# A change to a kernel

A Trainium2 kernel in raw Bass. Each change is traced through the code before it is run; then its result is given, and at the end why.

## The inputs

The reference program's inputs, by name, type and shape:

~~~text
x: float32 [6250, 256]
src: int32 [106250]
dst: int32 [106250]
L0_gnn_W: float32 [256, 256]
L0_gnn_a_src: float32 [4, 64]
L0_gnn_a_dst: float32 [4, 64]
L0_ffn_Wr: float32 [256, 8]
L0_ffn_br: float32 [8]
L0_ffn_W1: float32 [8, 256, 512]
L0_ffn_b1: float32 [8, 512]
L0_ffn_W2: float32 [8, 512, 256]
L0_ffn_b2: float32 [8, 256]
L0_ffn_gamma: float32 [256]
L0_ffn_beta: float32 [256]
L1_gnn_W_in: float32 [256, 256]
L1_gnn_b_in: float32 [256]
L1_gnn_W_agg: float32 [3, 256, 256]
L1_gnn_W_self: float32 [3, 256, 256]
L1_gnn_b_hid: float32 [3, 256]
L1_gnn_W_out: float32 [256, 256]
L1_gnn_b_out: float32 [256]
L1_ffn_W_gat: float32 [256, 16]
L1_ffn_att_src: float32 [4, 4]
L1_ffn_att_dst: float32 [4, 4]
L1_ffn_b_gat: float32 [16]
L1_ffn_ln_gamma: float32 [16]
L1_ffn_ln_beta: float32 [16]
L1_ffn_W1: float32 [4, 256, 512]
L1_ffn_b1: float32 [4, 512]
L1_ffn_W2: float32 [4, 512, 256]
L1_ffn_b2: float32 [4, 256]
L1_ffn_edge_index: int32 [2, 131072]
~~~

## The kernel

This version passes the check below. Parts that the changes do not touch are left out, as marked.

~~~python
from contextlib import ExitStack
import numpy as np
import concourse.bass as bass
from concourse import mybir
ALU = mybir.AluOpType
ACT = mybir.ActivationFunctionType
AX = mybir.AxisListType
F32 = mybir.dt.float32
BF16 = mybir.dt.bfloat16
I32 = mybir.dt.int32
U8 = mybir.dt.uint8
P = 128
N = 6250
D = 256
EB = -(-N // P)
NB = EB + 1
# ... lines 17 to 24 left out
QRT = 4
RING = 4 * QRT
# ... lines 27 to 44 left out
def build_program(nc, A, out, consts, flips, where):
    with ExitStack() as ctx:
        def sb(name, shape, dt=F32):
            return ctx.enter_context(nc.sbuf_tensor(name, shape, dt))
        def sem(name):
            return ctx.enter_context(nc.semaphore(name))
# ... lines 51 to 55 left out
        IDENT, ONES, IOTA, PCOL = con("ident"), con("ones"), con("iota"), con("pcol")
        X = sb("X", [P, NB, D])
# ... lines 58 to 62 left out
        Hv = ar(H0, NB * D).rearrange("p (b d) -> p b d", d=D)
        Sv = ar(S0, 2 * GRP * P).rearrange("p (h t n) -> p h t n", h=2, t=GRP)
        Qv = ar(S0, RING * P).rearrange("p (h t n) -> p h t n", h=4, t=QRT)
# ... lines 66 to 75 left out
        loops_ready = sem("loops_ready")
        PSUM = ctx.enter_context(nc.psum_tensor("PSUM", [P, 8 * 512], F32))
        PB = [PSUM[:, 512 * i:512 * (i + 1)] for i in range(8)]
# ... lines 79 to 87 left out
        met = sem("met")
        asked, answered = sem("asked"), sem("answered")
        loaded = sem("loaded")
        sp_go = sem("sp_go")
        pool_go, pool_done = sem("pool_go"), sem("pool_done")
# ... lines 93 to 97 left out
        def pairs_of(eng, n, body, start=0):
# ... lines 99 to 103 left out
        sp_key = sem("sp_key")
        key_room = sem("key_room")
# ... lines 106 to 122 left out
        def sort_vector(dve, g):
# ... lines 124 to 147 left out
            def step(s):
                nonlocal cur
                v = bufs[cur].rearrange("p (n two s) -> p n two s", two=2, s=s)
                w = bufs[1 - cur].rearrange("p (n two s) -> p n two s", two=2, s=s)
                exchange(v[:, :, 0, :], v[:, :, 1, :], w[:, :, 0, :], w[:, :, 1, :])
                cur = 1 - cur
# ... lines 154 to 207 left out
        turned = {g: [] for g in range(3)}
# ... lines 209 to 222 left out
        rows_ready = sem("rows_ready")
        keys_kept = sem("keys_kept")
        raw_in = sem("raw_in")
        rows_before = [sum(G["tq"] for G in GRAPHS[:g]) for g in range(3)]
        raw_free = sem("raw_free")
        keep_done = sem("keep_done")
# ... lines 229 to 307 left out
        def count_tensor(pe, g):
# ... lines 309 to 316 left out
            pe.matmul(PB[2][:, 0:NB], ONES[0:EB, :], diagonal, start=True, stop=True).then_inc(answered, 1)
# ... lines 318 to 333 left out
        def tiles_vector(dve, g):
            tq = GRAPHS[g]["tq"]
            L = tq * P
# ... lines 337 to 368 left out
        def tiles_sync(sp, g):
            tq = GRAPHS[g]["tq"]
            L = tq * P
# ... lines 372 to 377 left out
        def graph_loads(g):
            L = GRAPHS[g]["tq"] * P
# ... lines 380 to 383 left out
        root = sem("root")
# ... lines 385 to 388 left out
        root_go = sem("root_go")
# ... lines 390 to 415 left out
        class Dense:
            def __init__(self, name, chunks, weight, n):
                self.chunks, self.weight, self.n = chunks, weight, n
                self.rows_in, self.turned, self.cols_in, self.multiplied, self.taken = (
                    sem(f"{name}_{x}") for x in ("rows_in", "turned", "cols_in", "multiplied", "taken"))
            def each(self, eng, body):
                for j in range(2):
                    body(j, j, True, False)
                with eng.Fori(1, NB // 2 - 1) as i:
                    for j in range(2):
                        body(2 * i + j, j, False, False)
                for j in range(2):
                    body(NB - 2 + j, j, False, True)
            def vector(self, dve, produce, take):
                def body(b, j, first, last):
                    if not last:
                        dve.wait_ge(self.turned, b + 1)
                        dve.wait_ge(self.turned, 1)
                        produce(dve, IN[:, j, :], b + 2)
                        dve.drain().then_inc(self.rows_in, 1)
                    dve.wait_ge(self.multiplied, b + 1)
                    dve.wait_ge(self.multiplied, 1)
                    take(dve, PB[2 + j], b)
                    dve.drain().then_inc(self.taken, 1)
                for j in range(2):
                    produce(dve, IN[:, j, :], j)
                    dve.drain().then_inc(self.rows_in, 1)
                self.each(dve, body)
            def scalar(self, act):
                def body(b, j, first, last):
                    act.wait_ge(self.turned, b + 1)
                    act.wait_ge(self.turned, 1)
                    if not first:
                        act.wait_ge(self.multiplied, b - 1)
                        act.wait_ge(self.multiplied, 1)
                    act.copy(XT[:, j, 0:P * self.chunks], PB[j][:, 0:P * self.chunks]).then_inc(self.cols_in, 1)
                self.each(act, body)
            def tensor(self, pe):
                def turn(b, j, first):
                    pe.wait_ge(self.rows_in, b + 1)
                    pe.wait_ge(self.rows_in, 1)
                    if not first:
                        pe.wait_ge(self.cols_in, b - 1)
                        pe.wait_ge(self.cols_in, 1)
                    for k in range(self.chunks):
                        t = pe.transpose(PB[j][:, k * P:(k + 1) * P], IN[:, j, k * P:(k + 1) * P], IDENT)
                    t.then_inc(self.turned, 1)
                def body(b, j, first, last):
                    if not (last and j == 1):
                        turn(b + 1, 1 - j, first and j == 0)
                    pe.wait_ge(self.cols_in, b + 1)
                    pe.wait_ge(self.cols_in, 1)
                    if not first:
                        pe.wait_ge(self.taken, b - 1)
                        pe.wait_ge(self.taken, 1)
                    for k in range(self.chunks):
                        m = pe.matmul(PB[2 + j][:, 0:self.n], XT[:, j, k * P:(k + 1) * P], self.weight(k),
                                      start=(k == 0), stop=(k == self.chunks - 1))
                    m.then_inc(self.multiplied, 1)
                turn(0, 0, True)
                self.each(pe, body)
        def quarters_of(eng, n, body):
            for h in range(4):
                body(0, h, True)
            with eng.Fori(1, n) as i:
                for h in range(4):
                    body(i, h, False)
        landed = [sem(f"landed{h}") for h in range(4)]
        told = sem("told")
        rounds = [0]
        class Gather:
            def __init__(self, name, g, table, width, pitch):
                self.steps = GRAPHS[g]["t"] // RING
                self.table, self.width = table, width
                self.ring = ar(GR0, RING * pitch).rearrange("p (h t w) -> p h t w", h=4, t=QRT)
                self.before = rounds[0]
                rounds[0] += self.steps
            def tell(self, act, i, h, first, used=None):
                if not first:
                    act.wait_ge(landed[h], 16 * QRT * (i + self.before))
                    act.wait_ge(landed[h], 16 * QRT * (self.before + 1))
                    if used:
                        used(i, h)
                act.copy(IDX[:, h, :], srce_i[:, bass.ds((4 * i + h) * QRT, QRT)])
                act.drain().then_inc(told, 1)
            def fetch(self, pool, i, h):
# ... lines 502 to 504 left out
                for j in range(QRT):
                    pool.indirect_dma_start(self.ring[:, h, j, 0:self.width], None, self.table,
                                            bass.IndirectOffsetOnAxis(IDX[:, h, j:j + 1], 0)).then_inc(landed[h], 16)
        class Kept(Gather):
            def pool(self, pool):
                quarters_of(pool, self.steps, lambda i, h, first: self.fetch(pool, i, h))
            def scalar(self, act, to):
                def used(i, h):
                    act.copy(to(4 * i + h - 4), self.ring[:, h, :, 0:self.width])
                quarters_of(act, self.steps, lambda i, h, first: self.tell(act, i, h, first, used))
                for h in range(4):
                    act.wait_ge(landed[h], 16 * QRT * (self.steps + self.before))
                    used(self.steps, h)
        class KeptBySync(Gather):
            def __init__(self, *args):
                super().__init__(*args)
                self.served = [sem(f"served{h}") for h in range(4)]
            def pool(self, pool):
                def body(i, h, first):
                    pool.wait_ge(self.served[h], 32 * i + 16)
                    if not isinstance(i, int):
                        pool.nop(nofuse=True)
                    for j in range(QRT):
                        pool.indirect_dma_start(self.ring[:, h, j, 0:self.width], None, self.table,
                                                bass.IndirectOffsetOnAxis(IDX[:, h, j:j + 1], 0)).then_inc(landed[h], 16)
                quarters_of(pool, self.steps, body)
            def sync(self, sp, to):
                def body(i, h, first):
                    if not first:
                        sp.wait_ge(landed[h], 16 * QRT * (i + self.before))
                        sp.wait_ge(landed[h], 16 * QRT * (self.before + 1))
                        sp.dma_start(to(4 * i + h - 4), self.ring[:, h, :, :].rearrange("p t w -> p (t w)")).then_inc(self.served[h], 16)
                    sp.dma_start(IDX[:, h, :], srce_i[:, bass.ds((4 * i + h) * QRT, QRT)]).then_inc(self.served[h], 16)
                quarters_of(sp, self.steps, body)
                for h in range(4):
                    sp.wait_ge(landed[h], 16 * QRT * (self.steps + self.before))
                    sp.dma_start(to(4 * self.steps + h - 4), self.ring[:, h, :, :].rearrange("p t w -> p (t w)")).then_inc(self.served[h], 16)
            def all_kept(self, dve):
                for h in range(4):
                    dve.wait_ge(self.served[h], 32 * self.steps)
        IOTAB = ar(GR0 + 1700, 64).bitcast(BF16)
        BT4 = BT[:, :].bitcast(I32)
        def blocks_of(eng, g, size):
            blocks = []
            for k in range(size // 4):
# ... lines 550 to 557 stand in the diff
                self.prepared, self.multiplied, self.added = (
                    sem(f"{name}_{x}") for x in ("prepared", "multiplied", "added"))
                self.columns = sem(f"{name}_columns") if weights else None
            def pool(self, pool):
                def body(i, h, first):
                    if not first:
                        pool.wait_ge(self.multiplied, QRT * (4 * i + h - 3))
                        pool.wait_ge(self.multiplied, 1)
                    self.gather.fetch(pool, i, h)
                quarters_of(pool, self.steps, body)
# ... lines 568 to 575 stand in the diff
                    act.wait_ge(landed[h], 16 * QRT * (self.gather.before + 1))
                    act.copy(self.gather.ring[:, h, :, D:D + 4], self.weights(4 * i + h)).then_inc(self.columns, 1)
                for h in range(4):
                    body(0, h, True)
                with act.Fori(1, self.steps) as i:
                    for h in range(4):
                        column(i - 1, h)
                        body(i, h, False)
                for h in range(4):
                    column(self.steps - 1, h)
            def prepare(self, dve, i, h, j):
                g = 4 * i + h
                dve.tensor_scalar(Qv[:, h, j, :], IOTA, RELE[:, bass.ds(g * QRT + j, 1)], None, ALU.is_equal).then_inc(self.prepared, 1)
                if self.weights is not None:
                    if j == 0:
                        dve.wait_ge(landed[h], 16 * QRT * (i + 1 + self.gather.before))
                        dve.wait_ge(landed[h], 16 * QRT * (self.gather.before + 1))
                    v = self.gather.ring[:, h, j, 0:D].rearrange("p (h d) -> p h d", h=4)
                    w = self.weights(g)[:, j, :].rearrange("p (h o) -> p h o", o=1).to_broadcast([P, 4, D // 4])
                    dve.tensor_tensor(v, v, w, ALU.mult).then_inc(self.prepared, 1)
            def vector(self, dve):
                def step(i, h, first, last):
                    g = 4 * i + h
                    blocks = blocks_of(dve, g, QRT)
                    ahead = (i, h + 1) if h < 3 else (i + 1, 0)
                    for j in range(QRT):
                        if not (last and h == 3):
                            self.prepare(dve, *ahead, j)
                        dve.wait_ge(self.multiplied, QRT * g + j + 1)
                        dve.wait_ge(self.multiplied, 1)
                        if not (first and h == 0 and j == 0):
                            dve.wait_ge(self.added, QRT * g + j)
                            dve.wait_ge(self.added, 1)
                        acc = ar(ACC0, NB * ACCW)[:, bass.ds(blocks[j] * ACCW, self.width)]
# ... lines 610 to 615 stand in the diff
                    for h in range(4):
                        step(i, h, False, False)
                for h in range(4):
                    step(self.steps - 1, h, False, True)
                dve.drain()
            def tensor(self, pe):
                def body(i, h, first):
                    pe.wait_ge(landed[h], 16 * QRT * (i + 1 + self.gather.before))
                    pe.wait_ge(landed[h], 16 * QRT * (self.gather.before + 1))
                    if self.weights is not None:
                        pe.wait_ge(self.columns, 4 * i + h + 1)
                        pe.wait_ge(self.columns, 1)
                    for j in range(QRT):
                        tile = QRT * (4 * i + h) + j
                        pe.wait_ge(self.prepared, self.ready_by_tile * (tile + 1))
                        pe.wait_ge(self.prepared, 1)
                        if not first or h >= 2:
                            pe.wait_ge(self.added, tile - 2 * QRT + 1)
# ... lines 634 to 640 stand in the diff
                self.g, self.t = g, GRAPHS[g]["t"]
                self.steps = self.t // (2 * GRP)
                self.rows, self.width, self.blocks, self.same = rows, width, blocks, same
                self.prepared, self.multiplied, self.kept, self.split, self.rest, self.bt_in = (
                    sem(f"{name}_{x}") for x in ("prepared", "multiplied", "kept", "split", "rest", "bt_in"))
                n = GRP * width
                self.left = room[:, 0:2 * n].rearrange("p (h n) -> p h n", h=2)
                self.parts = room[:, 2 * n:5 * n].bitcast(BF16).rearrange("p (h t k w) -> p h t k w", h=2, t=GRP, k=3)
                self.S = marks.bitcast(BF16).rearrange("p (h t n) -> p h t n", h=2, t=GRP)
            def vector(self, dve):
                def body(i, h, first):
                    g = 2 * i + h
                    if not first:
                        dve.wait_ge(self.multiplied, g - 1)
                        dve.wait_ge(self.multiplied, 1)
# ... lines 656 to 669 left out
                pairs_of(dve, self.steps, body)
            def add_tiles(self, dve, tiles, out):
# ... lines 672 to 674 left out
                dve.wait_ge(self.kept, 2 * self.steps)
                dve.drain()
                for c in range(self.width):
# ... lines 678 to 681 left out
                with dve.Fori(0, EB) as b:
                    tile = dve.value_load(LAST[0:1, bass.ds(b, 1)], min_val=0, max_val=self.t - 1)
                    dve.tensor_copy(out[:, bass.ds(b * self.width, self.width)], flat[:, bass.ds(tile * self.width, self.width)])
                dve.memset(out[:, EB * self.width:NB * self.width], 0.0)
                dve.drain()
            def scalar(self, act):
                row = btD[self.g].rearrange("p (o q) -> o (p q)", o=1).to_broadcast([P, GRAPHS[self.g]["tq"] * P])
                act.dma_start(self.blocks, row).then_inc(self.bt_in, 16)
                def keep(g, h):
                    act.wait_ge(self.multiplied, g + 1)
                    act.wait_ge(self.multiplied, 1)
                    act.nop(nofuse=True)
                    act.copy(self.rows(g), PB[h][:, 0:GRP * self.width]).then_inc(self.kept, 1)
                def body(i, h, first):
                    g = 2 * i + h
                    left = self.left[:, h, :].rearrange("p (t w) -> p t w", t=GRP)
                    rows = self.rows(g).rearrange("p (t w) -> p t w", t=GRP)
                    act.copy(self.parts[:, h, :, 0, :], rows).then_inc(self.split, 1)
                    for k in (1, 2):
                        act.wait_ge(self.rest, 2 * g + k)
                        act.wait_ge(self.rest, 1)
                        act.copy(self.parts[:, h, :, k, :], left).then_inc(self.split, 1)
                    if not (first and h == 0):
                        keep(g - 1, 1 - h)
                pairs_of(act, self.steps, body)
                keep(2 * self.steps - 1, 1)
            def tensor(self, pe):
                def body(i, h, first):
# ... lines 710 to 721 left out
                    m.then_inc(self.multiplied, 1)
                pairs_of(pe, self.steps, body)
        class Spread:
            def __init__(self, name, g, rel, marks, edt, room, rounds):
                self.g, self.t = g, GRAPHS[g]["t"]
                self.steps = self.t // (2 * GRP)
                self.rounds = list(zip(rounds, rounds[1:]))
                self.rel_in = [sem(f"{name}_rel_in{h}") for h in (0, 1)]
                self.marked, self.multiplied, self.kept, self.bt_in = (
                    sem(f"{name}_{x}") for x in ("marked", "multiplied", "kept", "bt_in"))
                self.REL = rel.bitcast(BF16).rearrange("p (h c) -> p h c", h=2)
                self.S = marks.bitcast(BF16).rearrange("p (h t n) -> p h t n", h=2, t=GRP)
                self.edt = edt.bitcast(BF16)
                self.bt = room[0:EB, 0:288].bitcast(U8)
                self.hot = room[0:EB, 288:384].bitcast(BF16)
                self.parts = room[0:EB, 384:1152].bitcast(BF16).rearrange("p (k n) -> p k n", k=3)
                self.left = edt[0:EB, 0:512]
# ... lines 739 to 741 left out
            def loads(self, eng):
                row = btD[self.g].rearrange("p (o q) -> o (p q)", o=1).to_broadcast([EB, GRAPHS[self.g]["tq"] * P])
                eng.dma_start(self.bt[:, 0:GRAPHS[self.g]["tq"] * P], row).then_inc(self.bt_in, 16)
                def body(i, h, first):
                    if not first:
                        eng.wait_ge(self.marked, 2 * i + h - 1)
                        eng.wait_ge(self.marked, 1)
                    n = GRP * P
                    eng.dma_start(self.REL[:, h, :], relD[self.g][0:1, bass.ds((2 * i + h) * n, n)].to_broadcast([P, n])
                                  ).then_inc(self.rel_in[h], 16)
                pairs_of(eng, self.steps, body)
            def vector(self, dve, ed):
# ... lines 754 to 764 left out
                def keep(g, h):
                    dve.wait_ge(self.multiplied, g + 1)
                    dve.wait_ge(self.multiplied, 1)
# ... lines 768 to 781 left out
                    def body(i, h, first):
                        dve.wait_ge(self.rel_in[h], 16 * (i + 1))
                        dve.wait_ge(self.rel_in[h], 16)
                        dve.tensor_scalar(self.S[:, h, :, :].rearrange("p t n -> p (t n)"), self.REL[:, h, :], PCOL, None,
                                          ALU.is_equal).then_inc(self.marked, 1)
                        if not (isinstance(i, int) and h == 0):
                            keep(2 * i + h - 1, 1 - h)
# ... lines 789 to 791 left out
            def tensor(self, pe):
# ... lines 793 to 796 left out
                for start, end in self.rounds:
# ... lines 798 to 805 left out
                    def body(i, h, first):
                        g = 2 * i + h
                        pe.wait_ge(self.marked, g + 1)
                        pe.wait_ge(self.marked, 1)
                        if not first:
                            pe.wait_ge(self.kept, g - 1)
                            pe.wait_ge(self.kept, 1)
                        for j in range(GRP):
                            m = pe.matmul(PB[h][:, 12 * j:12 * j + 12], self.S[:, h, j, :],
                                          self.edt[:, bass.ds(((g - 2 * start) * GRP + j) * 12, 12)], start=True, stop=True)
                        m.then_inc(self.multiplied, 1)
                    pairs_of(pe, end, body, start)
        edge_tmp = ARENA[0:4, S0 + 800:S0 + 800 + P]
        laid_out = sem("laid_out")
        edge4 = sb("edge4", [P, 16])
        row4 = ARENA[0:4, S0:S0 + 6 * P]
        exp_go, exp_done = sem("exp_go"), sem("exp_done")
        class Weights:
            def __init__(self, g, es, ed, te, dst, pen):
                G = GRAPHS[g]
                self.g, self.tq, self.t = g, G["tq"], G["t"]
                self.L = self.tq * P
                self.es, self.ed, self.dst, self.pen = es, ed, dst, pen
                self.te = te.rearrange("p (h l) -> p h l", h=4)
# ... lines 830 to 833 left out
            def carry(self, dve, back):
# ... lines 835 to 838 left out
                first, last, val = row4[:, 0:P], row4[:, P:2 * P], row4[:, 2 * P:3 * P]
# ... lines 840 to 859 left out
                turn = slice(None, None, -1) if back else slice(None)
# ... lines 861 to 865 left out
            def scan(self, dve, back, first):
                L = self.L
# ... lines 868 to 872 left out
            def vector(self, dve):
                tq, L, T = self.tq, self.L, self.t
# ... lines 875 to 907 left out
            def carry_tensor(self, pe):
# ... lines 909 to 913 left out
                pe.transpose(PB[3][:, 0:4], row4[:, 5 * P:6 * P], IDENT[0:4, 0:4]).then_inc(answered, 1)
# ... lines 915 to 929 left out
        class Experts:
            def __init__(self, name, n, weights_at, bias, fxt, fht, xin):
                self.n = n
                self.rows_in, self.turned, self.cols_in, self.hidden, self.curved, self.mixed, self.added = (
                    sem(f"{name}_{x}") for x in ("rows_in", "turned", "cols_in", "hidden", "curved", "mixed", "added"))
                self.w1 = [ar(a, 1024).rearrange("p (k f) -> p k f", k=2) for a in weights_at]
                self.w2 = [ar(a + 1024, 1024).rearrange("p (f d) -> p f d", f=4) for a in weights_at]
                self.b1 = [bias[:, 4 * e:4 * e + 4] for e in range(n)]
                self.FXT = fxt.rearrange("p (k n) -> p k n", k=2)
                self.FHT = fht.rearrange("p (a f n) -> p a f n", a=2, f=4)
                self.XIN = xin.rearrange("p (j d) -> p j d", j=2)
            def each(self, eng, body):
                body(0, True, False)
                with eng.Fori(1, NB // 2 - 1) as i:
                    body(i, False, False)
                body(NB // 2 - 1, False, True)
            def turn(self, pe, i):
                pe.wait_ge(self.rows_in, i + 1)
                pe.wait_ge(self.rows_in, 1)
                for j in range(2):
                    for k in range(2):
                        t = pe.transpose(PB[0][:, k * 256 + j * P:k * 256 + (j + 1) * P], self.XIN[:, j, k * P:(k + 1) * P], IDENT)
                t.then_inc(self.turned, 1)
            def tensor(self, pe):
# ... lines 954 to 961 left out
                def body(i, first, last):
# ... lines 963 to 965 left out
                    for e in range(n):
# ... lines 967 to 972 left out
                        if not (first and e < 2):
                            pe.wait_ge(self.added, i * n + e - 1)
                            pe.wait_ge(self.added, 1)
# ... lines 976 to 982 left out
            def scalar(self, act, behind=None):
                n = self.n
                def columns(i):
                    act.wait_ge(self.turned, i + 1)
                    act.wait_ge(self.turned, 1)
                    act.copy(self.FXT[:, :, :].rearrange("p k n -> p (k n)"), PB[0][:, :]).then_inc(self.cols_in, 1)
# ... lines 989 to 1006 left out
            def vector(self, dve, rows, take):
                n = self.n
                def put(i):
                    rows(i)
                    dve.drain().then_inc(self.rows_in, 1)
                def body(i, first, last):
                    for e in range(n):
                        if e == n - 1 and not last:
                            dve.wait_ge(self.turned, i + 1)
                            dve.wait_ge(self.turned, 1)
                            put(i + 1)
                        dve.wait_ge(self.mixed, i * n + e + 1)
                        dve.wait_ge(self.mixed, 1)
                        take(i, e, PB[5 + e % 2], first)
# ... lines 1021 to 1075 left out
        def extend(dve, w, n, att, heads, tmp, to):
            dve.tensor_tensor(tmp, w, att, ALU.mult)
            dve.drain()
            dve.tensor_reduce(to, tmp.rearrange("p (h d) -> p h d", h=heads), AX.X, ALU.add)
            dve.drain()
        def block(V, b):
            return V[:, bass.ds(b, 1), :].rearrange("p a d -> p (a d)")
# ... lines 1083 to 1085 left out
        loads, load_sem, load_total = {}, {}, {}
        def define_load(name, pairs, behind=None):
            loads[name] = pairs
            load_sem[name] = load_sem[behind] if behind else sem(f"load_{name}")
            load_total[name] = 16 * len(pairs) + (load_total[behind] if behind else 0)
        def load(sp, name):
            for dst, src in loads[name]:
                sp.dma_start(dst, src, allow_slow_non_contiguous=True).then_inc(load_sem[name], 16)
# ... lines 1094 to 1097 left out
        last = N - (EB - 1) * P
# ... lines 1099 to 1103 left out
        define_load("x_end", [(X[0:last, EB - 1, :], A["x"][(EB - 1) * P:N, :])])
        for g in range(3):
            define_load(f"graph{g}", graph_loads(g), f"graph{g - 1}" if g else None)
        BIASR = sb("BIASR", [P, D])
        sage_w = lambda m: ar(WS0 + 512 * m, 512).rearrange("p (k n) -> p k n", k=2)
        mats = [A["L1_gnn_W_in"]] + [A[f"L1_gnn_W_{x}"][l] for l in range(3) for x in ("agg", "self")] + [A["L1_gnn_W_out"]]
        define_load("sage", [(sage_w(m), rows_by_chunk(a)) for m, a in enumerate(mats)])
        biases = [A["L1_gnn_b_in"]] + [A["L1_gnn_b_hid"][l] for l in range(3)] + [A["L1_gnn_b_out"]]
        for m, a in enumerate(biases):
            define_load(f"bias{m}", [(BIASR[:, :], row(a))], f"bias{m - 1}" if m else None)
# ... lines 1114 to 1126 left out
        zeroed = sem("zeroed")
        es_kept = sem("es_kept")
        chosen = sem("chosen")
        chosen_in = sem("chosen_in")
        stored = sem("stored")
        weighted = sem("weighted")
        finished = sem("finished")
        def chunk_stores(sp, table, V, width, taken, s, base):
            for c in range(5):
                sp.wait_ge(taken, 10 * (c + 1))
                dst = table[10 * c * P:10 * (c + 1) * P, :].rearrange("(b p) d -> p b d", p=P)
                sp.dma_start(dst, V[:, 10 * c:10 * (c + 1), 0:width]).then_inc(s, 16)
            sp.wait_ge(s, base + 80)
        first = Dense("project", 2, lambda k: WX[:, k, :], D + 8)
        es_gather = Kept("es", 0, esD, 4, 4)
        spread0 = Spread("spread0", 0, ar(GR0 + 1024, 1024), ar(S0, 1024), ar(ACC0, GRAPHS[0]["t"] * 6), ar(ACC0 + 5400, 1152), (0, 55))
        ES0, ED0, TE0 = (ar(H0 + k * 3584, 3584) for k in range(3))
        weights0 = Weights(0, ES0.rearrange("p (t h) -> p t h", h=4), ED0.rearrange("p (t h) -> p t h", h=4),
                           TE0, DSTS[0], ar(ACC0 + 10000, 900))
        hp_gather = Gather("hp", 0, tabD, D, ACCW)
        def edge_weights(g):
            return ES0[:, bass.ds(g * QRT * 4, QRT * 4)].rearrange("p (t h) -> p t h", h=4)
        sums0 = Sums("sums0", hp_gather, ACCW, edge_weights)
        W12 = ar(W0 + 10830, 2)
        experts0 = Experts("experts0", 2, (W0, W0 + 2048), ar(W0 + 8192, 8), ar(GR0, 512), ar(GR0 + 512, 2048), ar(GR0 + 2560, 512))
# ... lines 1152 to 1159 stand in the diff
        G1 = ar(ACC0, 1152 * 20).rearrange("p (t n) -> p t n", n=20)
        ED2, TE2 = ar(24192, 4608), ar(28800, 4608)
        g1_gather = KeptBySync("g1", 2, t20D, 20, 20)
        spread2 = Spread("spread2", 2, ar(28800, 1024), ar(S0, 1024), ar(30216, 36 * 2 * GRP * 6), ar(23040, 1152), (0, 36, 71))
        weights2 = Weights(2, G1[:, :, 16:20], ED2.rearrange("p (t h) -> p t h", h=4), TE2, DSTS[2], SRCE[:, :])
        ACC2 = ar(24192, NB * 20)
        sums2 = NarrowSums("sums2", 2, lambda g: ar(ACC0, 1152 * 20)[:, bass.ds(g * GRP * 20, GRP * 20)], 20,
                           ar(GR0 + 512, 800), ar(S0, 1024), ar(GR0 + 1400, 288).bitcast(U8), SRCE[:, :])
        experts1 = Experts("experts1", 4, (22720, 24768, 26816, 30216), ESN[:, :, :].rearrange("p b h -> p (b h)"), ar(32264, 512), ar(32776, 2048), ar(34824, 512))
        YS = ar(28864, 1024).rearrange("p (a n) -> p a n", a=2)
        yD = [dram(f"yD{e}", (NP, D)) for e in range(4)]
        y_kept = [sem(f"y_kept{a}") for a in range(2)]
        YB = 5
        YC = [ar(5120 * c, 4 * YB * D).rearrange("p (e b d) -> p e b d", e=4, b=YB) for c in range(4)]
        y_back = [sem(f"y_back{c}") for c in range(4)]
        B24 = [BIASR[:, :]] + [ar(35336 + e * D, D) for e in range(3)]
        x_done = sem("x_done")
# ... lines 1177 to 1182 left out
        def normalise_all(dve):
            with dve.Fori(0, NB // 2) as i:
                for j in range(2):
                    normalise(dve, block(Hv, 2 * i + j), X, 2 * i + j)
# ... lines 1187 to 1190 left out
        def _(dve):
            dve.memset(X[:, EB - 1:NB, :], 0.0)
            dve.drain().then_inc(zeroed, 1)
            dve.wait_ge(load_sem["start"], load_total["start"])
# ... lines 1195 to 1197 left out
            dve.wait_ge(load_sem["x"], load_total["x"])
            dve.wait_ge(load_sem["x_end"], load_total["x_end"])
            stats_vector(dve, X)
            def keep(dve, bank, b):
                dve.tensor_copy(block(Hv, b), bank[:, 0:D])
                dve.tensor_copy(block(ESN, b), bank[:, D:D + 4])
                dve.tensor_copy(block(EDN, b), bank[:, D + 4:D + 8])
            first.vector(dve, lambda dve, to, b: normalise(dve, to[:, 0:D], X, b), keep)
# ... lines 1206 to 1220 left out
            dve.wait_ge(load_sem["dst0"], load_total["dst0"])
# ... lines 1222 to 1239 left out
            dve.wait_ge(load_sem["router"], load_total["router"])
# ... lines 1241 to 1246 left out
            dve.tensor_reduce(sumx, Hv.rearrange("p b d -> p d b"), AX.X, ALU.add)
# ... lines 1248 to 1278 left out
            def add_expert(i, e, bank, first):
                gate = W12[:, e:e + 1]
                for j in range(2):
                    to = block(Hv, 2 * i + j)
                    dve.scalar_tensor_tensor(out=to, in0=bank[:, j * D:(j + 1) * D], scalar=gate, in1=to, op0=ALU.mult, op1=ALU.add)
                dve.drain().then_inc(experts0.added, 1)
                for j in range(2):
                    to = block(Hv, 2 * i + j)
                    dve.scalar_tensor_tensor(out=to, in0=B2[:, e * D:(e + 1) * D], scalar=gate, in1=to, op0=ALU.mult, op1=ALU.add)
                dve.drain()
            experts0.vector(dve, lambda i: dve.tensor_copy(experts0.XIN[:, :, :], Hv[:, bass.ds(2 * i, 2), :]), add_expert)
            stats_vector(dve, Hv)
            with dve.Fori(0, NB // 2) as i:
                for j in range(2):
                    normalise(dve, block(Hv, 2 * i + j), Hv, 2 * i + j)
            dve.drain()
            dve.tensor_tensor(Hv, Hv, over_blocks(GAMMA), ALU.mult)
            dve.tensor_tensor(X[:, :, :], X[:, :, :], over_blocks(BETA), ALU.add)
            dve.drain()
            dve.tensor_tensor(X[:, :, :], X[:, :, :], Hv, ALU.add)
            dve.drain()
            stats_vector(dve, X)
            dve.wait_ge(load_sem["sage"], load_total["sage"])
            dve.wait_ge(load_sem["bias0"], load_total["bias0"])
            def enter_take(dve, bank, b):
                dve.tensor_tensor(block(Hv, b), bank[:, 0:D], BIASR[:, :], ALU.add)
            enter.vector(dve, lambda dve, to, b: normalise(dve, to[:, 0:D], X, b), enter_take)
            def room_for_sums(dve, ga):
                dve.memset(ga.ring[:, :, :, D:D + 1], 1.0)
                dve.memset(ar(ACC0, NB * ACCW), 0.0)
            room_for_sums(dve, hop_gather[0])
# ... lines 1310 to 1326 stand in the diff
                if l < 2:
                    room_for_sums(dve, hop_gather[l + 1])
                    dve.drain().then_inc(met, 1)
                    dve.wait_ge(met, MEETING * (5 + l))
            dve.drain().then_inc(sp_go, 1)
            dve.wait_ge(load_sem["bias4"], load_total["bias4"])
            def leave_take(dve, bank, b):
                dve.tensor_tensor(block(X, b), block(X, b), bank[:, 0:D], ALU.add)
                dve.drain()
                dve.tensor_tensor(block(X, b), block(X, b), BIASR[:, :], ALU.add)
            leave.vector(dve, lambda dve, to, b: dve.tensor_copy(to[:, 0:D], block(Hv, b)), leave_take)
            stats_vector(dve, X)
            dve.drain().then_inc(sp_go, 1)
            dve.wait_ge(load_sem["gat1"], load_total["gat1"])
# ... lines 1341 to 1343 left out
            project2.vector(dve, lambda dve, to, b: normalise(dve, to[:, 0:D], X, b),
                            lambda dve, bank, b: dve.tensor_copy(block(T20, b), bank[:, 0:24]))
# ... lines 1346 to 1351 left out
            def keep_result(i, e, bank, first):
# ... lines 1353 to 1355 left out
                bias = B24[e].rearrange("p (o d) -> p o d", o=1).to_broadcast([P, 2, D])
                dve.tensor_tensor(YS[:, e % 2, :].rearrange("p (j d) -> p j d", j=2), bank[:, 0:2 * D].rearrange("p (j d) -> p j d", j=2),
                                  bias, ALU.add)
                dve.drain().then_inc(experts1.added, 1)
            dve.wait_ge(load_sem["experts1"], load_total["experts1"])
# ... lines 1361 to 1366 left out
            dve.wait_ge(load_sem["dst2"], load_total["dst2"])
# ... lines 1368 to 1384 left out
            dve.wait_ge(load_sem["small2"], load_total["small2"])
# ... lines 1386 to 1422 left out
            def add_results(i, slot):
# ... lines 1424 to 1426 left out
                for e in range(4):
                    for k in range(YB):
                        to = block(X, b0 + k)
# ... lines 1430 to 1439 left out
        def _(act):
# ... lines 1441 to 1473 left out
            act.wait_ge(load_sem["experts1"], load_total["experts1"])
            def store_result(i, e):
                act.wait_ge(experts1.added, 4 * i + e + 1)
                act.wait_ge(experts1.added, 1)
# ... lines 1478 to 1490 left out
            act.wait_ge(spread2.multiplied, 2 * spread2.steps)
# ... lines 1492 to 1500 left out
        def _(pe):
# ... lines 1502 to 1541 left out
            pe.wait_ge(load_sem["experts1"], load_total["experts1"])
# ... lines 1543 to 1550 left out
        def _(pool):
# ... lines 1552 to 1577 left out
        def _(sp):
# ... lines 1579 to 1590 left out
            sp.wait_ge(load_sem["graph0"], load_total["graph0"])
            sp.wait_ge(load_sem["dst0"], load_total["dst0"])
# ... lines 1593 to 1616 left out
            sp.wait_ge(load_sem["graph1"], load_total["graph1"])
            chunk_stores(sp, tabD, Hv, D, enter.taken, stored, 96)
            load(sp, "bias1")
            sp.wait_ge(load_sem["bias1"], load_total["bias1"])
            sp.drain().then_inc(met, 1)
            sp.wait_ge(met, MEETING * 4)
            for l in range(2):
                chunk_stores(sp, tabD, Hv, D, mixes[l].taken, stored, 176 + 80 * l)
                load(sp, f"bias{l + 2}")
                sp.wait_ge(load_sem[f"bias{l + 2}"], load_total[f"bias{l + 2}"])
# ... lines 1627 to 1634 left out
            sp.wait_ge(load_sem["graph2"], load_total["graph2"])
# ... lines 1636 to 1654 left out
            sp.dma_start(out[(EB - 1) * P:N, :], X[0:last, EB - 1, :]).then_inc(finished, 16)
# ... lines 1656 to 1676 left out
~~~

## The check

Each version is built for the chip and then run in the instruction-level simulator with its race detector on. The run must end, and the outputs must be finite and agree with the reference within bounds. A version can fail by a data race, a semaphore race, a deadlock, NaN or inf, wrong values, a read of memory that it has not written, or a refusal by the build. The simulator fills memory that was never written with NaN and refuses most reads of bytes that still belong to an earlier tile. The race detector takes semaphore waits and drains, with what follows from them, as order. Queue order serves between TensorE's matmuls and transposes, except in the row-tile case below; on another engine it does not order a compute instruction's write after an earlier compute instruction's read, whatever the distance. It also counts as data races, when nothing orders them, two engines on one PSUM bank and 32-partition quadrant, reads included; two matmuls from different row tiles of one tiling mode into one bank and quadrant; and two Pool instructions in which different Q7 cores both read or both write the same 16 partitions, the cores being counted from each operand's start partition. A wait on an engine's compute instruction covers its earlier compute instructions. Most reads of SBUF or PSUM bytes last written under another tensor's name are refused, padding included.

## Change 1, to the kernel above

~~~diff
--- before.py
+++ after.py
@@ -550,8 +550,57 @@
                 word = eng.value_load(BT4[0:1, bass.ds(g * (size // 4) + k, 1)], min_val=0, max_val=(NB - 1) * 0x01010101)
                 blocks += [((word >> (8 * j)) & 63).with_bounds(min_val=0, max_val=NB - 1) for j in range(4)]
             return blocks
+        class SelfPart:
+            def __init__(self, name, weight):
+                self.weight = weight
+                self.staged, self.turned, self.copied, self.multiplied = (
+                    sem(f"{name}_{x}") for x in ("staged", "turned", "copied", "multiplied"))
+                self.T = Hv[:, NB - 1, :]
+            def each(self, eng, steps, body):
+                def step(i, first, last, put, get):
+                    for h in range(4):
+                        body(i, h, first, last, put, get)
+                step(0, True, False, False, False)
+                step(1, False, False, True, False)
+                with eng.Fori(2, EB + 1) as i:
+                    step(i, False, False, True, True)
+                step(EB + 1, False, False, False, True)
+                with eng.Fori(EB + 2, steps - 1) as i:
+                    step(i, False, False, False, False)
+                step(steps - 1, False, True, False, False)
+            def vector(self, dve, i, put, get):
+                if get:
+                    dve.wait_ge(self.multiplied, i - 1)
+                    dve.wait_ge(self.multiplied, 1)
+                    for k in range(2):
+                        to = block(Hv, i - 2)[:, k * P:(k + 1) * P]
+                        dve.tensor_tensor(to, PB[2 + k][:, 320:448], BIASR[:, k * P:(k + 1) * P], ALU.add)
+                if put:
+                    dve.tensor_copy(self.T, block(Hv, i - 1))
+                    dve.drain().then_inc(self.staged, 1)
+            def turn(self, pe, i):
+                pe.wait_ge(self.staged, i)
+                pe.wait_ge(self.staged, 1)
+                for k in range(2):
+                    t = pe.transpose(PB[k][:, 320:448], self.T[:, k * P:(k + 1) * P], IDENT)
+                t.then_inc(self.turned, 1)
+            def scalar(self, act, i):
+                act.wait_ge(self.turned, i - 1)
+                act.wait_ge(self.turned, 1)
+                for k in range(2):
+                    act.copy(self.T[:, k * P:(k + 1) * P], PB[k][:, 320:448])
+                act.drain().then_inc(self.copied, 1)
+            def multiply(self, pe, i):
+                pe.wait_ge(self.copied, i - 1)
+                pe.wait_ge(self.copied, 1)
+                for n in range(2):
+                    for k in range(2):
+                        m = pe.matmul(PB[2 + n][:, 320:448], self.T[:, k * P:(k + 1) * P], self.weight(k)[:, n * P:(n + 1) * P],
+                                      start=(k == 0), stop=(k == 1))
+                m.then_inc(self.multiplied, 1)
         class Sums:
-            def __init__(self, name, gather, width, weights=None):
+            def __init__(self, name, gather, width, weights=None, aside=None):
+                self.aside = aside
                 self.gather, self.width, self.weights = gather, width, weights
                 self.steps = gather.steps
                 self.ready_by_tile = 1 if weights is None else 2
@@ -568,8 +617,12 @@
             def scalar(self, act):
                 def body(i, h, first):
                     self.gather.tell(act, i, h, first)
-                if self.weights is None:
-                    quarters_of(act, self.steps, body)
+                if self.aside:
+                    def both(i, h, first, last, put, get):
+                        body(i, h, first)
+                        if get and h == 3:
+                            self.aside.scalar(act, i)
+                    self.aside.each(act, self.steps, both)
                     return
                 def column(i, h):
                     act.wait_ge(landed[h], 16 * QRT * (i + 1 + self.gather.before))
@@ -610,6 +663,14 @@
                         dve.tensor_tensor(acc, acc, PB[4 * (h % 2) + j][:, 0:self.width], ALU.add).then_inc(self.added, 1)
                 for j in range(QRT):
                     self.prepare(dve, 0, 0, j)
+                if self.aside:
+                    def both(i, h, first, last, put, get):
+                        if h == 1:
+                            self.aside.vector(dve, i, put, get)
+                        step(i, h, first, last)
+                    self.aside.each(dve, self.steps, both)
+                    dve.drain()
+                    return
                 for h in range(4):
                     step(0, h, True, False)
                 with dve.Fori(1, self.steps - 1) as i:
@@ -634,7 +695,16 @@
                             pe.wait_ge(self.added, 1)
                         pe.matmul(PB[4 * (h % 2) + j][:, 0:self.width], Qv[:, h, j, :], self.gather.ring[:, h, j, 0:self.width],
                                   start=True, stop=True).then_inc(self.multiplied, 1)
-                quarters_of(pe, self.steps, body)
+                def both(i, h, first, last, put, get):
+                    body(i, h, first)
+                    if get and h == 0:
+                        self.aside.multiply(pe, i)
+                    if put and h == 2:
+                        self.aside.turn(pe, i)
+                if self.aside:
+                    self.aside.each(pe, self.steps, both)
+                else:
+                    quarters_of(pe, self.steps, body)
         LAST = sb("LAST", [1, EB], I32)
         class NarrowSums:
             def __init__(self, name, g, rows, width, room, marks, blocks, same):
@@ -1152,8 +1222,9 @@
         B2 = ar(W0 + 8256, 2 * D)
         enter = Dense("enter", 2, lambda k: sage_w(0)[:, k, :], D)
         hop_gather = [Gather(f"hop{l}", 1, tabD, D, ACCW) for l in range(3)]
-        hops = [Sums(f"hops{l}", hop_gather[l], D + 1) for l in range(3)]
-        mixes = [Dense(f"mix{l}", 4, (lambda l: lambda k: sage_w(1 + 2 * l + k // 2)[:, k % 2, :])(l), D) for l in range(3)]
+        selfs = [SelfPart(f"self{l}", (lambda l: lambda k: sage_w(2 + 2 * l)[:, k, :])(l)) for l in range(3)]
+        hops = [Sums(f"hops{l}", hop_gather[l], D + 1, None, selfs[l]) for l in range(3)]
+        mixes = [Dense(f"mix{l}", 2, (lambda l: lambda k: sage_w(1 + 2 * l)[:, k, :])(l), D) for l in range(3)]
         leave = Dense("leave", 2, lambda k: sage_w(7)[:, k, :], D)
         T20 = ar(ACC0, NB * 24).rearrange("p (b n) -> p b n", n=24)
         project2 = Dense("project2", 2, lambda k: WG[:, k, :], 24)
@@ -1310,17 +1381,16 @@
             dve.drain().then_inc(met, 1)
             dve.wait_ge(met, MEETING * 4)
             for l in range(3):
+                dve.wait_ge(load_sem[f"bias{l + 1}"], load_total[f"bias{l + 1}"])
                 hops[l].vector(dve)
                 dve.tensor_scalar(RS[:, :], ACCv[:, :, D], 1.0, None, ALU.max)
                 dve.drain()
                 dve.reciprocal(RS[:, :], RS[:, :])
                 dve.drain()
-                dve.wait_ge(load_sem[f"bias{l + 1}"], load_total[f"bias{l + 1}"])
                 def mix_in(dve, to, b):
                     dve.tensor_scalar(to[:, 0:D], ar(ACC0, NB * ACCW)[:, bass.ds(b * ACCW, D)], RS[:, bass.ds(b, 1)], None, ALU.mult)
-                    dve.tensor_copy(to[:, D:2 * D], block(Hv, b))
                 def mix_take(dve, bank, b):
-                    dve.tensor_tensor(block(Hv, b), bank[:, 0:D], BIASR[:, :], ALU.add)
+                    dve.tensor_tensor(block(Hv, b), block(Hv, b), bank[:, 0:D], ALU.add)
                     dve.drain()
                     dve.tensor_scalar(block(Hv, b), block(Hv, b), 0.0, None, ALU.max)
                 mixes[l].vector(dve, mix_in, mix_take)
~~~

### Trace

1. The hunks in order.
   - New class `SelfPart`: semaphores staged, turned, copied, multiplied. Buffer `self.T = Hv[:, NB - 1, :]` (block 49). Transposes go to `PB[0]` and `PB[1]` columns 320:448, products to `PB[2]` and `PB[3]` columns 320:448. DVE writes `Hv` blocks i-2 and reads `BIASR`.
   - `Sums.__init__` takes `aside`.
   - `Sums.scalar`: the ACT loop follows `aside.each`, and `aside.scalar(act, i)` runs after `tell(i, 3)` when `get`.
   - `Sums.vector`: `aside.vector` runs before `step(i, 1)`.
   - `Sums.tensor`: `multiply(i)` after `body(i, 0)`, `turn(i)` after `body(i, 2)`.
   - Construction: `selfs`, `hops` with aside, and `mixes` with 2 chunks instead of 4.
   - DVE main: the bias wait moves ahead of `hops[l].vector`, the second half of `mix_in` goes, and `mix_take` adds onto `Hv`.

2. Trips of `each`, with EB = 49 and NB = 50. Step 0 has neither flag. Step 1 has put, steps 2..49 have put and get, step 50 has get only, steps 51..steps-2 have neither, and then comes the last. Put stages block i-1, so 0..48. Get finishes block i-2, so 0..48. Every real block is covered once. This needs `steps` of at least 53. `GRAPHS[1]["t"]` is left out, so the count is not settled here.

3. Semaphore values. `staged` reaches i after DVE's put at step i, and `turn(i)` waits for i. `turned` is i after that. `scalar(i)` waits `turned` i-1, first 1 at i = 2, and raises `copied` to i-1. `multiply(i)` waits `copied` i-1 and raises `multiplied` to i-1. `vector(i)` waits for that. The counts match at i = 2, 3, 49 and 50.

4. Can these waits close a cycle? At step i, PE in `multiply(i)` needs ACT past `tell(i, 3)`, which waits `landed[3]` for round i-1. Pool's fetch of (i-1, 3) waits `multiplied` 16(i-1), that is PE through (i-2, 3), already done. ACT also needs `turn(i-1)`, earlier in PE's program. DVE at (i, 1) waits `multiply(i)`, which follows `body(i, 0)`; that body needs marks prepared in DVE's step (i-1, 3) and adds up to eight tiles back. No cycle appears.

5. Is `T` safe? DVE writes it at put. PE transposes it, then ACT overwrites it after `turned`, which comes after both reads. PE multiplies after the drained `copied`. DVE's next put at i follows `dve.wait_ge(self.multiplied, i - 1)` in the same call; at i = 1 there is no earlier user. This closes by those waits. Block 49 is all padding, since 6250 rows end in block 48.

6. Operands. The DVE add takes one PSUM input and one SBUF input. The ACT copy reads PSUM and writes SBUF. The transposes and products are 128 fp32 columns, ending at column 448 of 512. The sums use columns 0:257, so bytes do not overlap. A group with `start=True` clears the bank's bits, but the sums' groups are single matmuls and each two-matmul product group is issued without another matmul in between, so no partial sum loses its bits.

7. Are the banks shared safely between engines? Disjoint columns do not help: the Trainium skill's PSUM page states that two engines on one bank and quadrant collide whatever the address, reads included, and all these accesses span 128 partitions. The orders must therefore be traced.

8. `turn(i)` against DVE's adds. PE's `body(i, 2)` has 4*(h%2) = 0, so tiles j = 0..3 go to PB[0]..PB[3]. For i = 1 the tiles are 24..27. DVE adds tile 24 with `dve.tensor_tensor(acc, acc, PB[4 * (h % 2) + j][:, 0:self.width], ALU.add)`, reading PB[0] after `multiplied` 25. Meanwhile PE goes on to tiles 25, 26 and 27, whose last wait is `added` at tile - 2*QRT + 1 = 20, covering adds through tile 19. Then `turn(1)` waits only `staged` 1 and transposes into PB[0] and PB[1].

9. Does `staged` 1 imply add 24? It is raised in `aside.vector`, which `both` calls when h == 1, before `step(1, 1)`; adds 20..23 and 24 come after it in DVE's program. The other PE waits in `body(1, 2)` are `prepared` through 28, raised in `step(1, 1)` at j = 3, again before add 24. `landed` says nothing about DVE's add. In the other direction, add 24 waits `multiplied` 25, raised by the matmul of tile 24, before the transposes. So the PE write to PB[0] and the DVE read of PB[0] have no order. PB[1] and add 25 are the same case. Even a schedule that keeps them apart in time leaves no semaphore path.

10. `multiply(i)` against adds. After `body(2, 0)`, tiles 32..35, PE waits `copied` 1 and writes PB[2] and PB[3]. DVE adds tiles 34 and 35 from those banks after `multiplied` 35 and 36. ACT's `copied` depends on `tell` and `turned`, not on these adds, so this pair is also unordered.

11. ACT's read against PE and DVE. `scalar(2)` copies from PB[0] after `turned` 1. PE runs `body(1, 3)` on banks 4..7, then `body(2, 0)`, which writes PB[0] for tile 32 before reaching the `copied` wait in `multiply(2)`. That matmul waits `added` 25, `landed`, and `prepared` 33. `landed[0]` for round 2 follows `tell(2, 0)`, which precedes ACT's copy. So PE can write PB[0] while ACT reads it. DVE's add 24 and ACT's read of PB[0] are likewise unordered.

12. Remaining places. The new bias wait is met: sp loads bias1 before its `met` increment, and loads bias2 and bias3 in its loop behind `chunk_stores`. `mix_take` reads `Hv` after the `dve.drain()` that ends `both`. With 2 chunks, `Dense` reads only IN columns 0:256, which `mix_in` writes. These close.

13. Weighing. Byte ranges, counts and waits hold together, and no cycle was found. The new PSUM users share banks 0..3 with the sums, and nothing ties the aside's PE writes to DVE's adds of the tiles just issued. The earliest pair is `turn(1)` into PB[0] against the add of tile 24, in the first hop, independent of the unseen number of steps. It is unordered on every schedule, so the forecast is a data race reported as a PSUM bank conflict.

Verdict before the run: it fails with a data race (chance of passing: 4 in 100).

### Result

The version failed with a data race.

~~~text
PsumBankConflict: PSUM bank conflict (core 0): DVE READ(PSUM) and the earlier PE WRITE(PSUM) both use PSUM bank 0, partitions 0-31, and nothing orders them: the earlier instruction is PE instruction #3732 and engine DVE is only synchronized with PE instructions through #3728.
Prior Instruction I-16376 :  PE Matmult wait:S[self0_staged]>=1 out=[dt.float32@PSUM_set+320:[[4096, 128], [1, 128]]] in=[dt.float32@CON_set:[[402, 128], [1, 128]], dt.float32@ARENA_set+25544:[[36104, 128], [1, 128]]] start_tensor_calc=True stop_tensor_calc=True is_transpose=True tile_size=(128, 128) tile_position=(0, 0) 
Current Instruction I-5106 : DVE TensorTensor out=[dt.float32@ARENA_set:R[DVE_tmp_5113][[36104, 128], [1, 257]]] in=[dt.float32@ARENA_set:R[DVE_tmp_5113][[36104, 128], [1, 257]], dt.float32@PSUM_set:[[4096, 128], [1, 257]]] op=AluOpType.add  update:S[hops0_added]++1
~~~

## Trying a fix

Steps 8 and 9 found it: PE #3732, waiting `self0_staged` >= 1, is `turn(1)`'s transpose into bank 0 at column 320; the DVE read is tile 24's add, ordered only through #3728. Steps 10 and 11 name the same slip for `multiply` and ACT's copy; all three are mended.

~~~diff
--- before.py
+++ after.py
@@ -697,8 +697,15 @@
                                   start=True, stop=True).then_inc(self.multiplied, 1)
                 def both(i, h, first, last, put, get):
+                    if get and h == 0:
+                        pe.wait_ge(self.aside.copied, i - 1)
+                        pe.wait_ge(self.aside.copied, 1)
                     body(i, h, first)
                     if get and h == 0:
+                        pe.wait_ge(self.added, QRT * 4 * i + 4)
+                        pe.wait_ge(self.added, 1)
                         self.aside.multiply(pe, i)
                     if put and h == 2:
+                        pe.wait_ge(self.added, QRT * (4 * i + 2) + 2)
+                        pe.wait_ge(self.added, 1)
                         self.aside.turn(pe, i)
                 if self.aside:
~~~

`added` 16i+10 puts `turn` behind the adds in PB[0] and PB[1]; 16i+4 does so for `multiply` in PB[2] and PB[3]. `copied` ends ACT's read before `body(i, 0)`. The product reads precede the `prepared` increments that `body(i, 2)` awaits. No wait needs later PE work: `tell(i, 3)` needs round i-1 landed, which PE already required. The left-out lines and the unseen step count remain the risk. Chance of passing: 88 in 100.

The patched version passed the check.

The run confirms that the patched version passes in the simulator; it was not run on a chip. The patch cures the fault: each new wait ends another engine's accesses to a bank before PE writes it. The aside stays whole. Given up is some overlap: PE holds `body(i, 0)` until ACT's copy, and the aside until the adds. The pairs of steps 10 and 11 were not run alone, so the need for their waits rests on the code.

## Why change 1 failed

The rule is the check's and that of the Trainium skill's PSUM page: two engines on one bank and quadrant conflict whatever the columns. In the kernel before the change every sum's matmul after a hop's first eight waits for the add that freed its bank, and nothing else enters the banks while a hop's sums run. On a chip (not run) that page gives `PSUM_COLLISION` and wrong read data if the accesses overlap, so harm is possible.

The trace in hindsight. The forecast was right, by the real cause. Steps 8 and 9 decided it; recounted, 27 - 8 + 1 = 20 holds. One closure in step 5 is false: "at i = 1 there is no earlier user". Block 49 was used by `enter_take` and the fifth chunk store, which reads blocks 40 to 49; DVE's wait on `met`, which sp raises after `chunk_stores`, orders them in the first hop. In the later hops the earlier users are `mix_take` and the store behind it; DVE's wait on `met` is printed, sp's increment is among the left-out lines. Step 12 misplaces its drain: it does not end `both` but follows `self.aside.each` in `Sums.vector`, and it still comes before `mix_take`. Step 2 left `steps` open because the graph's tile count is left out; the patched version keeps that loop and passes, so it suffices. The further pairs in steps 10 and 11 are unordered as traced, but no run reported them; the patched version orders them by its waits on `added` and `copied`.

To carry over. When new PE work is slipped into a running pipeline, check by bank and quadrant, not by columns, that waits or drains order every other engine's accesses there, reads included, before or after each new access, since a wait sized for the old reuse distance need not cover it. The same holds for a new reader, such as ACT's copy here, against the next write to its bank.
